# Attention score and value pipeline regrouped into two-key-block windows, with a new PSUM bank map, a deeper probability ring and a rescheduled main loop

A Trainium2 kernel in raw Bass for eight cores, reviewed for correctness before it was run.

## The reference

~~~python
import numpy as np
import jax
import jax.numpy as jnp
def _softmax(x, axis=-1):
    return jax.nn.softmax(x, axis=axis)
def _gelu(x):
    return jax.nn.gelu(x, approximate=True)
def _silu(x):
    return jax.nn.silu(x)
def _sigmoid(x):
    return jax.nn.sigmoid(x)
def _layernorm(x, axis=-1, eps=1e-5):
    m = jnp.mean(x, axis=axis, keepdims=True)
    v = jnp.var(x, axis=axis, keepdims=True)
    return (x - m) / jnp.sqrt(v + eps)
def _scatter_add(tgt, idx, src, axis=0):
    return tgt.at[idx].add(src)
def _segment_sum(src, seg, n):
    return jax.ops.segment_sum(src, seg, n)
kernel_name = 'mk_seq_postln_d1_jaxref_1024_1cb6d5'
def setup_inputs(seed: int = 0):
    np.random.seed(seed)
    _w = jnp.asarray
    def _L0_attn_setup():
        import jax, jax.numpy as jnp
        import numpy as np
        NUM_HEADS = 16
        key = jax.random.key(seed)
        kx, kq, kk, kv = jax.random.split(key, 4)
        N, S, D = (2, 4096, 1024)
        scale = 1.0 / np.sqrt(D)
        x = jax.random.normal(kx, (N, S, D), dtype=jnp.float32)
        Wq = jax.random.normal(kq, (D, D), dtype=jnp.float32) * scale
        Wk = jax.random.normal(kk, (D, D), dtype=jnp.float32) * scale
        Wv = jax.random.normal(kv, (D, D), dtype=jnp.float32) * scale
        return {'x': x, 'Wq': Wq, 'Wk': Wk, 'Wv': Wv}
    _L0_attn_in = _L0_attn_setup()
    def _L0_ffn_setup():
        import jax, jax.numpy as jnp
        import numpy as np
        HIDDEN = 1024
        NUM_EXPERTS = 16
        TOP_K = 6
        EPS = 1e-10
        key = jax.random.key(seed)
        k1, k2, k3, k4 = jax.random.split(key, 4)
        tokens = jax.random.normal(k1, (4, 2048, HIDDEN), dtype=jnp.float32)
        bound = 1.0 / np.sqrt(HIDDEN)
        router_w = jax.random.uniform(k2, (NUM_EXPERTS, HIDDEN), jnp.float32, -bound, bound)
        router_b = jax.random.uniform(k3, (NUM_EXPERTS,), jnp.float32, -bound, bound)
        expert_w = jax.random.normal(k4, (NUM_EXPERTS, HIDDEN, HIDDEN), dtype=jnp.float32) / np.sqrt(HIDDEN)
        return {'tokens': tokens, 'router_w': router_w, 'router_b': router_b, 'expert_w': expert_w}
    _L0_ffn_in = _L0_ffn_setup()
    _d = {
        "L0_attn_x": _L0_attn_in["x"],
        "L0_attn_Wq": _L0_attn_in["Wq"],
        "L0_attn_Wk": _L0_attn_in["Wk"],
        "L0_attn_Wv": _L0_attn_in["Wv"],
        "L0_ffn_router_w": _L0_ffn_in["router_w"],
        "L0_ffn_router_b": _L0_ffn_in["router_b"],
        "L0_ffn_expert_w": _L0_ffn_in["expert_w"],
    }
    _x0 = _d["L0_attn_x"]
    _d["L0_attn_x"] = jax.random.normal(jax.random.fold_in(jax.random.key(seed), 1), (4, 4096, 1024), dtype=_x0.dtype)
    del _x0
    return _d
def reference(L0_attn_x, L0_attn_Wq, L0_attn_Wk, L0_attn_Wv, L0_ffn_router_w, L0_ffn_router_b, L0_ffn_expert_w):
    def _L0_attn_ref(x, Wq, Wk, Wv):
        import jax, jax.numpy as jnp
        import numpy as np
        NUM_HEADS = 16
        N, S, D = x.shape
        H = NUM_HEADS
        hd = D // H
        q = (x @ Wq.T).reshape(N, S, H, hd).transpose(0, 2, 1, 3)
        k = (x @ Wk.T).reshape(N, S, H, hd).transpose(0, 2, 1, 3)
        v = (x @ Wv.T).reshape(N, S, H, hd).transpose(0, 2, 1, 3)
        energy = jnp.einsum('nhqd,nhkd->nhqk', q, k)
        attn = jax.nn.softmax(energy / jnp.sqrt(jnp.float32(hd)), axis=3)
        out = jnp.einsum('nhql,nhld->nhqd', attn, v)
        return out.transpose(0, 2, 1, 3).reshape(N, S, D)
    def _L0_ffn_ref(tokens, router_w, router_b, expert_w):
        import jax, jax.numpy as jnp
        import numpy as np
        HIDDEN = 1024
        NUM_EXPERTS = 16
        TOP_K = 6
        EPS = 1e-10
        B, S, H = tokens.shape
        E = expert_w.shape[0]
        T = B * S
        logits = jnp.einsum('bsh,eh->bse', tokens, router_w) + router_b
        probs = jax.nn.softmax(logits, axis=-1)
        top_p, top_i = jax.lax.top_k(probs, TOP_K)
        top_p = top_p / (jnp.sum(top_p, axis=-1, keepdims=True) + EPS)
        x = tokens.reshape(T, H)
        flat_i = top_i.reshape(T, TOP_K)
        flat_p = top_p.reshape(T, TOP_K)
        gate = jnp.zeros((T, E), dtype=flat_p.dtype)
        gate = gate.at[jnp.arange(T)[:, None], flat_i].add(flat_p)
        acc = jnp.maximum(jnp.sum(gate, axis=-1), EPS)
        out = jnp.zeros_like(x)
        for e in range(E):
            out = out + x @ expert_w[e] * gate[:, e:e + 1]
        out = (out / acc[:, None]).reshape(B, S, H)
        out = out + EPS * jnp.sum(top_p, axis=-1, keepdims=True)
        return out
    x = L0_attn_x
    x = _layernorm(x + _L0_attn_ref(x, L0_attn_Wq, L0_attn_Wk, L0_attn_Wv), axis=-1)
    x = _layernorm(x + _L0_ffn_ref(x, L0_ffn_router_w, L0_ffn_router_b, L0_ffn_expert_w), axis=-1)
    return x
~~~

## The kernel before

This version failed with a data race:

~~~text
PsumBankConflict: PSUM bank conflict (core 0): PE WRITE(s_PS) and the earlier PE WRITE(s_PS) both use PSUM bank 0, partitions 0-31, and nothing orders them: the earlier instruction is PE instruction #49 and engine PE is only synchronized with PE instructions through #48. PSUM collision: two Tensor Engine matmuls from different row tiles (stationary operands at SBUF partitions 0 and 64, tiling mode 64x128) write the same PSUM bank quadrant (partitions 0-127 and 0-127) without ordering. The PE array runs different row tiles of one tiling mode concurrently; on trn2 this is NRT error 1004 (PSUM_COLLISION) at 4 or more fp32 columns per matmul and silently wrong sums at 1-2 columns. Order the two with a semaphore wait, or put them on different banks. (neuron-cc's scheduler fences such pairs, in a pass concourse does not run; Tile serializes the accesses to each PSUM bank.)
Prior Instruction I-208 :  PE Matmult out=[dt.float32@s_PS_set:[[4096, 128], [1, 256]]] in=[dt.bfloat16@s_KV_set+16640:[[20736, 64], [1, 256]], dt.bfloat16@s_KV_set:[[20736, 64], [1, 128]]] start_tensor_calc=True stop_tensor_calc=True tile_size=(64, 128) tile_position=(0, 0) 
Current Instruction I-211 :  PE Matmult out=[dt.float32@s_PS_set+256:[[4096, 128], [1, 256]]] in=[dt.bfloat16@s_KV_set+1343744:[[20736, 64], [1, 256]], dt.bfloat16@s_KV_set+1327232:[[20736, 64], [1, 128]]] start_tensor_calc=True stop_tensor_calc=True tile_size=(64, 128) tile_position=(64, 0) 
~~~

~~~python
import numpy as np
import ml_dtypes
import concourse.bass as bass
import concourse.mybir as mybir
from concourse.bass_utils import run_bass_kernel_spmd
dt = mybir.dt
AF = mybir.ActivationFunctionType
ALU = mybir.AluOpType
AX = mybir.AxisListType
BF16 = ml_dtypes.bfloat16
D = 1024
SQ = 4096
TOK = 2048
NE = 16
CH = 8
NPAIR = 8
NSEC = SQ // 512
NKC = SQ // 128
NQB = TOK // 256
NT = TOK // 128
NUNIT = NPAIR * NQB * NKC
NGRP = (NUNIT + 2) // 3
EPS_LN = 1e-5
EPS_MOE = 1e-10
VW = 66
RING = 4
FIRST = 11
MM512 = 216.0
class Line:
    def __init__(self, sem):
        self.sem = sem
        self.n = 0
        self.fns = []
        self.passed = {}
    def do(self, fn):
        self.fns.append(fn)
    def tick(self, fn):
        self.n += 1
        self.fns.append(lambda e: fn(e).then_inc(self.sem, 1))
        return (self.sem, self.n)
    def wait(self, token):
        if token is None:
            return
        sem, v = token
        if self.passed.get(id(sem), 0) >= v:
            return
        self.passed[id(sem)] = v
        self.fns.append(lambda e: e.wait_ge(sem, v))
def build():
    nc = bass.Bass("TRN2", target_bir_lowering=False)
    d_xs = nc.dram_tensor("xs", [NSEC, 128, 4096], dt.float32, kind="ExternalInput").ap()
    d_xtm = nc.dram_tensor("xtm", [TOK, D], dt.float32, kind="ExternalInput").ap()
    d_wp = nc.dram_tensor("wp", [NPAIR, 128, 3072], dt.float32, kind="ExternalInput").ap()
    d_rw = nc.dram_tensor("rw", [128, CH * NE], dt.float32, kind="ExternalInput").ap()
    d_rb = nc.dram_tensor("rb", [128, 2 * NE], dt.float32, kind="ExternalInput").ap()
    d_ew = nc.dram_tensor("ew", [NE, 128, CH * D], dt.float32, kind="ExternalInput").ap()
    d_idb = nc.dram_tensor("idb", [128, 128], dt.bfloat16, kind="ExternalInput").ap()
    d_y = nc.dram_tensor("y", [TOK, D], dt.float32, kind="ExternalOutput").ap()
    cms = []
    def alloc(name, shape, dtype, psum=False):
        cm = nc.psum_tensor(name, shape, dtype) if psum else nc.sbuf_tensor(name, shape, dtype)
        cms.append(cm)
        return cm.__enter__()
    def mksem(name):
        cm = nc.semaphore(name)
        cms.append(cm)
        return cm.__enter__()
    idb = alloc("s_idb", [128, 128], dt.bfloat16)
    rwb = alloc("s_rwb", [128, CH * NE], dt.bfloat16)
    rb2 = alloc("s_rb2", [128, 2 * NE], dt.float32)
    XT = alloc("s_XT", [128, NSEC * 4096], dt.bfloat16)
    ACC = alloc("s_ACC", [128, NT * D], dt.float32)
    KV = alloc("s_KV", [128, 2 * (SQ + NKC * 2 * VW + TOK)], dt.bfloat16)
    WP = alloc("s_WP", [128, 2 * 3072], dt.bfloat16)
    PR = alloc("s_PR", [128, RING * 1536], dt.bfloat16)
    X1B = alloc("s_X1B", [128, 2 * D], dt.bfloat16)
    OB = alloc("s_OB", [128, 2 * 264], dt.float32)
    TMP = alloc("s_TMP", [128, 256], dt.float32)
    RZ = alloc("s_RZ", [128, 4], dt.float32)
    GT = alloc("s_GT", [128, NT * NE], dt.float32)
    EP2 = alloc("s_EP2", [128, NT], dt.float32)
    ST = alloc("s_ST", [128, 12], dt.float32)
    MV = alloc("s_MV", [128, NT * 2], dt.float32)
    LV = alloc("s_LV", [128, NT], dt.float32)
    RS = alloc("s_RS", [128, NT], dt.float32)
    LG = alloc("s_LG", [128, 32], dt.float32)
    EX = alloc("s_EX", [128, 32], dt.float32)
    SL = alloc("s_SL", [128, 32], dt.float32)
    M8 = alloc("s_M8", [128, 16], dt.float32)
    SM = alloc("s_SM", [128, 20], dt.float32)
    PS = alloc("s_PS", [128, 4096], dt.float32, psum=True)
    def bank(i, w=512):
        return PS[:, i * 512: i * 512 + w]
    def kt_buf(c):
        return KV[:, (c % 2) * SQ: (c % 2 + 1) * SQ]
    VOFF = 2 * SQ
    VSZ = NKC * 2 * VW
    def v_buf(c):
        return KV[:, VOFF + (c % 2) * VSZ: VOFF + (c % 2 + 1) * VSZ]
    QOFF = VOFF + 2 * VSZ
    def q_buf(c):
        return KV[:, QOFF + (c % 2) * TOK: QOFF + (c % 2 + 1) * TOK]
    def w_buf(c, m):
        o = (c % 2) * 3072 + m * 1024
        return WP[:, o: o + 1024]
    def xsec(s):
        return XT[:, s * 4096: (s + 1) * 4096]
    def acc(t, lo=0, hi=D):
        return ACC[:, t * D + lo: t * D + hi]
    X1T = XT[:, 0:NT * D]
    EWB = [XT[:, 16384:24576], XT[:, 24576:32768], KV[:, 0:8192], KV[:, 8192:16384]]
    gC = mksem("gC")
    gX = [mksem(f"gX{s}") for s in range(NSEC)]
    gW = [mksem("gW0"), mksem("gW1")]
    gE = [mksem(f"gE{i}") for i in range(4)]
    yA = [mksem(f"yA{i}") for i in range(NQB)]
    yO = mksem("yO")
    T = Line(mksem("tS"))
    V = Line(mksem("vS"))
    S = Line(mksem("sS"))
    G = Line(mksem("pS"))
    Y = Line(mksem("yS"))
    def load(line, dst, src, sem):
        line.do(lambda e: e.dma_start(out=dst, in_=src).then_inc(sem, 16))
    def vdrain():
        V.do(lambda v: v.drain())
    w_tok = {}
    x_tok = {}
    def load_w(c, gate=None):
        G.wait(gate)
        load(G, WP[:, (c % 2) * 3072: (c % 2 + 1) * 3072], d_wp[c], gW[c % 2])
        w_tok[c] = (gW[c % 2], 16 * (c // 2 + 1))
    load_w(0)
    for s in range(NSEC):
        load(G, xsec(s), d_xs[s], gX[s])
        x_tok[s] = (gX[s], 16)
    load_w(1)
    load(G, rwb[:, :], d_rw, gC)
    load(G, idb[:, :], d_idb, gC)
    load(G, rb2[:, :], d_rb, gC)
    const_tok = (gC, 48)
    x0_tok = {}
    Y.wait(x_tok[NSEC - 2])
    for t in range(NT):
        load(Y, acc(t), d_xtm[t * 128:(t + 1) * 128, :], yA[t // 2])
        x0_tok[t // 2] = (yA[t // 2], 32)
    V.do(lambda v: v.memset(KV[:, VOFF:VOFF + 2 * VSZ], 1.0))
    vdrain()
    free = {b: [] for b in range(8)}
    fill_banks = [[3, 4, 5, 7]]
    fu = [0]
    k_tok, q_tok, v_tok = {}, {}, {}
    unfinished = [False]
    def claim(b):
        for tok in free[b]:
            T.wait(tok)
    def fill_bank():
        b = fill_banks[0][fu[0] % len(fill_banks[0])]
        fu[0] += 1
        claim(b)
        return b
    def unit_kq(c, s, m):
        b = fill_bank()
        T.wait(w_tok[c])
        T.wait(x_tok[s])
        for dc in range(CH):
            def mm(t, dc=dc):
                return t.matmul(bank(b), w_buf(c, m)[:, dc * 128:(dc + 1) * 128],
                                xsec(s)[:, dc * 512:(dc + 1) * 512],
                                start=(dc == 0), stop=(dc == CH - 1))
            unfinished[0] = dc < CH - 1
            if dc < CH - 1:
                T.do(mm)
            else:
                done = T.tick(mm)
            if dc < CH - 1:
                yield MM512
        V.wait(done)
        dst = (kt_buf(c) if m == 0 else q_buf(c))[:, s * 512:(s + 1) * 512]
        tok = V.tick(lambda v: v.tensor_copy(dst, bank(b)))
        free[b] = [tok]
        (k_tok if m == 0 else q_tok)[(c, s)] = tok
        yield MM512
    def unit_v(c, s):
        b = fill_bank()
        T.wait(w_tok[c])
        T.wait(x_tok[s])
        for tt in range(4):
            for dc in range(CH):
                def mm(t, dc=dc, tt=tt):
                    return t.matmul(
                        PS[:, b * 512 + tt * 128: b * 512 + (tt + 1) * 128],
                        xsec(s)[:, dc * 512 + tt * 128: dc * 512 + (tt + 1) * 128],
                        w_buf(c, 2)[:, dc * 128:(dc + 1) * 128],
                        start=(dc == 0), stop=(dc == CH - 1))
                if (tt, dc) != (3, CH - 1):
                    T.do(mm)
                else:
                    done = T.tick(mm)
                unfinished[0] = (tt, dc) != (3, CH - 1)
                if dc % 4 == 3 and unfinished[0]:
                    yield MM512
        V.wait(done)
        dst = v_buf(c).rearrange("p (k h w) -> p k h w", h=2, w=VW)[:, s * 4:(s + 1) * 4, :, 0:64]
        src = bank(b).rearrange("p (k h w) -> p k h w", h=2, w=64)
        tok = V.tick(lambda v: v.tensor_copy(dst, src))
        free[b] = [tok]
        v_tok[(c, s)] = tok
        yield MM512
    def run(unit):
        for _ in unit:
            pass
    act = {}
    pending = []
    credit = [0.0]
    def fill(ns):
        credit[0] = min(credit[0] + ns, 5 * MM512)
        while pending and credit[0] >= MM512 / 2:
            cost = next(pending[0], None)
            if cost is None:
                pending.pop(0)
                continue
            credit[0] -= cost
            if not unfinished[0]:
                break
    def settle():
        while unfinished[0]:
            next(pending[0])
    def need(table, key):
        while key not in table:
            if next(pending[0], None) is None:
                pending.pop(0)
        return table[key]
    def split(j):
        c, r = divmod(j, NQB * NKC)
        qb, kc = divmod(r, NKC)
        return c, qb, kc
    def units(g):
        return range(3 * g, min(3 * g + 3, NUNIT))
    def block_at(i, h):
        k = 2 * i + h
        return (k % 3) * 512 + (k // 3) * 256
    def slot_of(g):
        return 0 if g < FIRST else g % 2
    def scores(g):
        base = slot_of(g) * 1536
        for b in range(3):
            claim(slot_of(g) * 3 + b)
        for i, j in enumerate(units(g)):
            c, qb, kc = split(j)
            T.wait(need(k_tok, (c, kc // 4)))
            T.wait(need(q_tok, (c, qb // 2)))
            for h in range(2):
                def mm(t, h=h, i=i, c=c, qb=qb, kc=kc):
                    rows = slice(h * 64, (h + 1) * 64)
                    o = base + block_at(i, h)
                    return t.matmul(PS[:, o:o + 256],
                                    kt_buf(c)[rows, kc * 128:(kc + 1) * 128],
                                    q_buf(c)[rows, qb * 256:(qb + 1) * 256],
                                    start=True, stop=True, tile_position=(h * 64, 0))
                if j == units(g)[-1] and h == 1:
                    done = T.tick(mm)
                else:
                    T.do(mm)
        S.wait(done)
        act[g] = S.tick(lambda s: s.activation(
            PR[:, (g % RING) * 1536:(g % RING + 1) * 1536],
            PS[:, base:base + 1536], AF.Exp, bias=-3.0, scale=0.125))
        for b in range(3):
            free[slot_of(g) * 3 + b] = [act[g]]
    def values(j):
        g, i = divmod(j, 3)
        c, qb, kc = split(j)
        T.wait(act[g])
        T.wait(need(v_tok, (c, kc // 4)))
        if kc == 0:
            claim(6)
        for h in range(2):
            for q in range(2):
                def mm(t, h=h, q=q):
                    o = 6 * 512 + (h * 2 + q) * VW
                    p = (g % RING) * 1536 + block_at(i, h) + q * 128
                    return t.matmul(PS[:, o:o + 65], PR[:, p:p + 128],
                                    v_buf(c)[:, (kc * 2 + h) * VW: (kc * 2 + h) * VW + 65],
                                    start=(kc == 0 and h == 0 and q == 0), stop=(kc == NKC - 1),
                                    skip_group_check=True)
                if kc == NKC - 1 and h == 1 and q == 1:
                    epilogue(c, qb, T.tick(mm))
                else:
                    T.do(mm)
    epi_tok = {}
    def epilogue(c, qb, done):
        ob = OB[:, (qb % 2) * 264:(qb % 2 + 1) * 264]
        V.wait(done)
        tok = V.tick(lambda v: v.tensor_copy(ob, bank(6, 264)))
        free[6] = [tok]
        epi_tok[(c, qb)] = tok
        V.wait(x0_tok[qb])
        o = ob.rearrange("p (h q w) -> p h q w", h=2, w=VW)
        rz = RZ[:, :].rearrange("p (h q) -> p h q", h=2)
        tmp = TMP[:, :].rearrange("p (h q w) -> p h q w", h=2, w=64)
        a = ACC[:, qb * 2 * D:(qb + 1) * 2 * D].rearrange("p (q w) -> p q w", q=2)
        vdrain()
        V.do(lambda v: v.reciprocal(rz, o[:, :, :, 64]))
        vdrain()
        for h in range(2):
            V.do(lambda v, h=h: v.tensor_tensor(
                tmp[:, h], o[:, h, :, 0:64],
                rz[:, h].unsqueeze(2).to_broadcast([128, 2, 64]), ALU.mult))
        vdrain()
        for h in range(2):
            lo = (2 * c + h) * 64
            V.do(lambda v, h=h, lo=lo: v.tensor_tensor(
                a[:, :, lo:lo + 64], tmp[:, h], a[:, :, lo:lo + 64], ALU.add))
    x1_tok, x1t_tok, gate_tok, mv_tok, rs_tok = {}, {}, {}, {}, {}
    def mv(t, k):
        return MV[:, t * 2 + k: t * 2 + k + 1]
    def stats(t):
        vdrain()
        for k in range(2):
            V.do(lambda v, k=k: v.bn_stats(ST[:, k * 6:(k + 1) * 6], acc(t, k * 512, (k + 1) * 512)))
        vdrain()
        mv_tok[t] = V.tick(lambda v: v.bn_aggr(MV[:, t * 2: t * 2 + 2], ST[:, :]))
    def rstd(t, n):
        S.wait(mv_tok[t + n - 1])
        var = MV[:, t * 2:(t + n) * 2].rearrange("p (i k) -> p i k", k=2)[:, :, 1]
        S.do(lambda s: s.activation(LV[:, t:t + n], var, AF.Ln, bias=eps_ap[:, :], scale=1.0))
        S.do(lambda s: s.drain())
        tok = S.tick(lambda s: s.activation(RS[:, t:t + n], LV[:, t:t + n], AF.Exp,
                                            bias=0.0, scale=-0.5))
        for i in range(n):
            rs_tok[t + i] = tok
    eps_ap = alloc("s_eps", [128, 1], dt.float32)
    V.do(lambda v: v.memset(eps_ap[:, :], EPS_LN))
    def x1b(t):
        return X1B[:, (t % 2) * D:(t % 2 + 1) * D]
    def normal1(t):
        V.wait(rs_tok[t])
        V.wait(x1t_tok.get(t - 2))
        V.do(lambda v: v.tensor_scalar(x1b(t), acc(t), mv(t, 0), RS[:, t:t + 1],
                                       ALU.subtract, ALU.mult))
        x1_tok[t] = V.tick(lambda v: v.tensor_scalar(acc(t), acc(t), mv(t, 0), RS[:, t:t + 1],
                                                     ALU.subtract, ALU.mult))
    def turn1(t, half):
        T.wait(x1_tok[t])
        T.wait(const_tok)
        b = fill_bank()
        for cc in range(4):
            def mm(t_, cc=cc):
                d0 = (half * 4 + cc) * 128
                return t_.matmul(PS[:, b * 512 + cc * 128: b * 512 + (cc + 1) * 128],
                                 x1b(t)[:, d0:d0 + 128], idb[:, :], start=True, stop=True)
            if cc < 3:
                T.do(mm)
            else:
                done = T.tick(mm)
        V.wait(done)
        dst = X1T[:, t * D + half * 512: t * D + (half + 1) * 512]
        x1t_tok[t] = V.tick(lambda v: v.tensor_copy(dst, bank(b)))
        free[b] = [x1t_tok[t]]
    lg_tok = {}
    def logits(qb):
        b = fill_bank()
        T.wait(x1t_tok[qb * 2 + 1])
        for i in range(2):
            t = qb * 2 + i
            for dc in range(CH):
                def mm(t_, t=t, i=i, dc=dc):
                    return t_.matmul(PS[:, b * 512 + i * NE: b * 512 + (i + 1) * NE],
                                     X1T[:, t * D + dc * 128: t * D + (dc + 1) * 128],
                                     rwb[:, dc * NE:(dc + 1) * NE],
                                     start=(dc == 0), stop=(dc == CH - 1))
                if (i, dc) != (1, CH - 1):
                    T.do(mm)
                else:
                    done = T.tick(mm)
        V.wait(done)
        V.wait(const_tok)
        free[b] = [V.tick(lambda v: v.tensor_tensor(LG[:, :], bank(b, 2 * NE), rb2[:, :], ALU.add))]
        l3 = LG[:, :].rearrange("p (i e) -> p i e", i=2)
        vdrain()
        V.do(lambda v: v.reduce_max(SM[:, 0:2], l3, axis=AX.X))
        vdrain()
        lg_tok[qb] = V.tick(lambda v: v.tensor_tensor(
            l3, l3, SM[:, 0:2].unsqueeze(2).to_broadcast([128, 2, NE]), ALU.subtract))
    ex_tok = {}
    def router_exp(qb):
        S.wait(lg_tok[qb])
        ex_tok[qb] = S.tick(lambda s: s.activation(EX[:, :], LG[:, :], AF.Exp, bias=0.0, scale=1.0))
    def gating(qb):
        V.wait(ex_tok[qb])
        e3 = EX[:, :].rearrange("p (i e) -> p i e", i=2)
        s3 = SL[:, :].rearrange("p (i e) -> p i e", i=2)
        m3 = M8[:, :].rearrange("p (i k) -> p i k", i=2)
        def sm(k):
            return SM[:, k * 2:(k + 1) * 2]
        def wide(ap):
            return ap.unsqueeze(2).to_broadcast([128, 2, NE])
        V.do(lambda v: v.reduce_sum(sm(1), e3, axis=AX.X))
        for i in range(2):
            V.do(lambda v, i=i: v.max(M8[:, i * 8:(i + 1) * 8], EX[:, i * NE:(i + 1) * NE]))
        vdrain()
        V.do(lambda v: v.reciprocal(sm(2), sm(1)))
        V.do(lambda v: v.reduce_sum(sm(3), m3[:, :, 0:6], axis=AX.X))
        V.do(lambda v: v.tensor_tensor(s3, e3, m3[:, :, 5:6].to_broadcast([128, 2, NE]), ALU.is_ge))
        vdrain()
        V.do(lambda v: v.tensor_tensor(sm(4), sm(3), sm(2), ALU.mult))
        vdrain()
        V.do(lambda v: v.tensor_scalar(sm(5), sm(4), EPS_MOE, None, ALU.add))
        vdrain()
        V.do(lambda v: v.reciprocal(sm(6), sm(5)))
        vdrain()
        V.do(lambda v: v.tensor_tensor(sm(7), sm(4), sm(6), ALU.mult))
        V.do(lambda v: v.tensor_tensor(sm(8), sm(2), sm(6), ALU.mult))
        vdrain()
        V.do(lambda v: v.tensor_scalar(EP2[:, qb * 2:(qb + 1) * 2], sm(7), EPS_MOE, None, ALU.mult))
        V.do(lambda v: v.tensor_scalar(sm(9), sm(7), EPS_MOE, None, ALU.max))
        vdrain()
        V.do(lambda v: v.reciprocal(sm(1), sm(9)))
        vdrain()
        V.do(lambda v: v.tensor_tensor(sm(3), sm(8), sm(1), ALU.mult))
        vdrain()
        V.do(lambda v: v.tensor_tensor(e3, e3, wide(sm(3)), ALU.mult))
        vdrain()
        g3 = GT[:, qb * 32:(qb + 1) * 32].rearrange("p (i e) -> p i e", i=2)
        gate_tok[qb] = V.tick(lambda v: v.tensor_tensor(g3, s3, e3, ALU.mult))
        vdrain()
    e_tok = {}
    mm_end = {}
    eps_tok = {}
    early = set()
    def load_e(e, gate=None):
        G.wait(gate)
        load(G, EWB[e % 4], d_ew[e], gE[e % 4])
        e_tok[e] = (gE[e % 4], 16 * (e // 4 + 1))
    def gcol(e, t):
        return GT[:, t * NE + e: t * NE + e + 1]
    def expert_early(e, t):
        T.wait(e_tok[e])
        T.wait(x1t_tok[t])
        early.add((e, t))
        for jh in range(2):
            b = fill_bank()
            for dc in range(CH):
                def mm(t_, dc=dc, jh=jh, b=b):
                    return t_.matmul(bank(b), X1T[:, t * D + dc * 128: t * D + (dc + 1) * 128],
                                     EWB[e % 4][:, dc * D + jh * 512: dc * D + (jh + 1) * 512],
                                     start=(dc == 0), stop=(dc == CH - 1))
                unfinished[0] = dc < CH - 1
                if dc < CH - 1:
                    T.do(mm)
                else:
                    done = T.tick(mm)
                if dc < CH - 1:
                    yield MM512
            V.wait(done)
            a = acc(t, jh * 512, (jh + 1) * 512)
            free[b] = [V.tick(lambda v, a=a, b=b: v.scalar_tensor_tensor(
                a, bank(b), gcol(e, t), a, ALU.mult, ALU.add))]
            if jh == 1:
                eps_due.append((t, free[b][0]))
            yield MM512
    eps_due = []
    def add_eps(t, after):
        S.wait(after)
        eps_tok[t] = S.tick(lambda s: s.activation(acc(t), acc(t), AF.Identity,
                                                   bias=EP2[:, t:t + 1], scale=1.0))
    slots = [0]
    nslots = [3]
    def expert(e, t):
        i = slots[0] % nslots[0]
        slots[0] += 1
        o = i * 1024
        claim(2 * i)
        claim(2 * i + 1)
        T.wait(e_tok[e])
        T.wait(x1t_tok[t])
        for jh in range(2):
            for dc in range(CH):
                def mm(t_, dc=dc, jh=jh):
                    return t_.matmul(PS[:, o + jh * 512: o + (jh + 1) * 512],
                                     X1T[:, t * D + dc * 128: t * D + (dc + 1) * 128],
                                     EWB[e % 4][:, dc * D + jh * 512: dc * D + (jh + 1) * 512],
                                     start=(dc == 0), stop=(dc == CH - 1))
                if (jh, dc) != (1, CH - 1):
                    T.do(mm)
                else:
                    done = T.tick(mm)
        mm_end[e] = done
        V.wait(done)
        V.wait(gate_tok[t // 2])
        V.wait(eps_tok.get(t))
        tok = V.tick(lambda v: v.scalar_tensor_tensor(
            acc(t), PS[:, o:o + 1024], gcol(e, t), acc(t), ALU.mult, ALU.add))
        free[2 * i] = free[2 * i + 1] = [tok]
        if e == 0:
            add_eps(t, tok)
    def normal2(t):
        V.wait(rs_tok[t])
        o_tok = V.tick(lambda v: v.tensor_scalar(acc(t), acc(t), mv(t, 0), RS[:, t:t + 1],
                                                 ALU.subtract, ALU.mult))
        Y.wait(o_tok)
        load(Y, d_y[t * 128:(t + 1) * 128, :], acc(t), yO)
    later = {}
    def at(g, fn):
        later.setdefault(g, []).append(fn)
    def proj_units(c):
        return [u for s in range(NSEC) for u in
                ([unit_kq(c, s, 0), unit_v(c, s)] + ([unit_kq(c, s, 1)] if s < NQB // 2 else []))]
    last0 = (NPAIR - 1) * NQB * NKC
    for qb in range(NQB - 1):
        base = (last0 + (qb + 1) * NKC) // 3 + 3
        for i in range(2):
            t = qb * 2 + i
            at(base + 1 + i, lambda t=t: stats(t))
            at(base + 4 + i, lambda t=t: normal1(t))
            at(base + 6 + 2 * i, lambda t=t: turn1(t, 0))
            at(base + 7 + 2 * i, lambda t=t: turn1(t, 1))
        at(base + 3, lambda qb=qb: rstd(qb * 2, 2))
        at(base + 11, lambda qb=qb: logits(qb))
        at(base + 12, lambda qb=qb: router_exp(qb))
        at(base + 13, lambda qb=qb: gating(qb))
        at(base + 14, lambda qb=qb: pending.extend(
            expert_early(0, t) for t in (qb * 2, qb * 2 + 1)))
    pending.extend(proj_units(0))
    per_pair = NQB * NKC
    todo = []
    for g in range(NGRP):
        if g == FIRST:
            settle()
            fill_banks[0] = [7]
        c = split(3 * g)[0]
        for j in units(g):
            if j % per_pair == 64 and c == 0:
                while pending:
                    run(pending.pop(0))
                pending.extend(proj_units(1))
            if j % per_pair == 16 and 0 < c < NPAIR - 1:
                pending.extend(proj_units(c + 1))
        scores(g)
        todo.extend(units(g))
        fresh = False
        while todo and todo[0] // 3 <= g - 2:
            j = todo[0]
            if j % NKC == 0 and fresh:
                break
            if j % NKC == 0 and j // 3 > g - 3 and g > 4:
                break
            values(todo.pop(0))
            fresh = j % NKC == NKC - 1
        fill(470.0 if c == 0 else 440.0)
        for fn in later.pop(g, []):
            settle()
            fn()
        nxt = split(min(3 * g + 3, NUNIT - 1))[0]
        if nxt != c and nxt < NPAIR:
            for unit in list(pending):
                run(unit)
            pending.clear()
        if nxt != c:
            if nxt + 1 < NPAIR:
                load_w(nxt + 1, (T.sem, T.n))
            else:
                load_e(0, (T.sem, T.n))
                load_e(1)
    while todo:
        values(todo.pop(0))
    att_end = (T.sem, T.n)
    load_e(2, att_end)
    load_e(3)
    settle()
    rest = list(pending)
    pending.clear()
    for unit in rest:
        run(unit)
    for g in sorted(later):
        for fn in later.pop(g):
            fn()
    for unit in pending:
        run(unit)
    pending.clear()
    for t, tok in eps_due:
        add_eps(t, tok)
    head = [(e, t) for e in range(2) for t in range(14) if (e, t) not in early]
    def ahead():
        if head:
            expert(*head[0])
            early.add(head.pop(0))
    stats(14)
    stats(15)
    rstd(14, 2)
    ahead()
    normal1(14)
    normal1(15)
    ahead()
    for t in (14, 15):
        turn1(t, 0)
        ahead()
        turn1(t, 1)
    ahead()
    logits(7)
    router_exp(7)
    ahead()
    gating(7)
    ahead()
    nslots[0] = 4
    for e in range(NE):
        for t in range(NT):
            if (e, t) in early:
                continue
            expert(e, t)
            if e == NE - 1:
                stats(t)
                rstd(t, 1)
                if t > 0:
                    normal2(t - 1)
        if e == 1:
            load_e(4, mm_end[0])
        if e + 3 < NE and e >= 2:
            load_e(e + 3, mm_end[e - 1])
    normal2(NT - 1)
    Y.wait((yO, 16 * NT))
    G.wait((yO, 16 * NT))
    with nc.Block() as block:
        @block.sync
        def _(e):
            for fn in Y.fns:
                fn(e)
        @block.gpsimd
        def _(e):
            for fn in G.fns:
                fn(e)
        @block.tensor
        def _(e):
            for fn in T.fns:
                fn(e)
        @block.vector
        def _(e):
            for fn in V.fns:
                fn(e)
        @block.scalar
        def _(e):
            for fn in S.fns:
                fn(e)
    for cm in cms[::-1]:
        cm.__exit__(None, None, None)
    return nc
_NC = None
def kernel(L0_attn_x, L0_attn_Wq, L0_attn_Wk, L0_attn_Wv,
           L0_ffn_router_w, L0_ffn_router_b, L0_ffn_expert_w):
    global _NC
    x = np.ascontiguousarray(np.asarray(L0_attn_x, dtype=np.float32))
    def by_pair(w):
        wt = np.asarray(w, np.float32).T.reshape(CH, 128, NPAIR, 128)
        return wt.transpose(2, 1, 0, 3)
    wp = np.ascontiguousarray(np.stack(
        [by_pair(L0_attn_Wk), by_pair(L0_attn_Wq), by_pair(L0_attn_Wv)], axis=2
    ).reshape(NPAIR, 128, 3072))
    rw = np.ascontiguousarray(np.asarray(L0_ffn_router_w, np.float32).T.reshape(
        CH, 128, NE).transpose(1, 0, 2).reshape(128, CH * NE))
    rb = np.ascontiguousarray(np.broadcast_to(
        np.tile(np.asarray(L0_ffn_router_b, np.float32), 2), (128, 2 * NE)))
    ew = np.ascontiguousarray(np.asarray(L0_ffn_expert_w, np.float32).reshape(
        NE, CH, 128, D).transpose(0, 2, 1, 3).reshape(NE, 128, CH * D))
    idb = np.eye(128, dtype=BF16)
    in_maps = []
    for core in range(8):
        n, h = core // 2, core % 2
        own = x[n, h * TOK:(h + 1) * TOK]
        other = x[n, (1 - h) * TOK:(2 - h) * TOK]
        xa = np.concatenate([own, other], axis=0).reshape(NSEC, 512, CH, 128)
        in_maps.append({
            "xs": np.ascontiguousarray(xa.transpose(0, 3, 2, 1).reshape(NSEC, 128, 4096)),
            "xtm": np.ascontiguousarray(own),
            "wp": wp, "rw": rw, "rb": rb, "ew": ew, "idb": idb,
        })
    if _NC is None:
        _NC = build()
    res = run_bass_kernel_spmd(_NC, in_maps, core_ids=list(range(8)))
    out = np.concatenate([r["y"] for r in res.results], axis=0)
    return out.reshape(4, SQ, D)
~~~

## The change

The score stage now works in windows of two key blocks by two heads. Each head of a pair has its own PSUM bank, so the two 64-row matmul tiles can run side by side and never share a bank. One exponential covers a 1024-column window, and a six-slot ring of probabilities feeds value matmuls that trail by about two windows. Projection units, the layernorm and router steps and the early expert work are rescheduled by window pair around this loop.

~~~diff
--- before.py
+++ after.py
@@ -17,15 +17,14 @@
 NSEC = SQ // 512
 NKC = SQ // 128
 NQB = TOK // 256
 NT = TOK // 128
-NUNIT = NPAIR * NQB * NKC
-NGRP = (NUNIT + 2) // 3
+WPB = NKC // 2
+NWIN = NPAIR * NQB * WPB
 EPS_LN = 1e-5
 EPS_MOE = 1e-10
 VW = 66
-RING = 4
-FIRST = 11
+RING = 6
 MM512 = 216.0
 class Line:
     def __init__(self, sem):
         self.sem = sem
@@ -71,9 +70,9 @@
     XT = alloc("s_XT", [128, NSEC * 4096], dt.bfloat16)
     ACC = alloc("s_ACC", [128, NT * D], dt.float32)
     KV = alloc("s_KV", [128, 2 * (SQ + NKC * 2 * VW + TOK)], dt.bfloat16)
     WP = alloc("s_WP", [128, 2 * 3072], dt.bfloat16)
-    PR = alloc("s_PR", [128, RING * 1536], dt.bfloat16)
+    PR = alloc("s_PR", [128, RING * 1024], dt.bfloat16)
     X1B = alloc("s_X1B", [128, 2 * D], dt.bfloat16)
     OB = alloc("s_OB", [128, 2 * 264], dt.float32)
     TMP = alloc("s_TMP", [128, 256], dt.float32)
     RZ = alloc("s_RZ", [128, 4], dt.float32)
@@ -146,9 +145,9 @@
         x0_tok[t // 2] = (yA[t // 2], 32)
     V.do(lambda v: v.memset(KV[:, VOFF:VOFF + 2 * VSZ], 1.0))
     vdrain()
     free = {b: [] for b in range(8)}
-    fill_banks = [[3, 4, 5, 7]]
+    fill_banks = [[4, 5, 7]]
     fu = [0]
     k_tok, q_tok, v_tok = {}, {}, {}
     unfinished = [False]
     def claim(b):
@@ -230,65 +229,60 @@
         while key not in table:
             if next(pending[0], None) is None:
                 pending.pop(0)
         return table[key]
-    def split(j):
-        c, r = divmod(j, NQB * NKC)
-        qb, kc = divmod(r, NKC)
-        return c, qb, kc
-    def units(g):
-        return range(3 * g, min(3 * g + 3, NUNIT))
-    def block_at(i, h):
-        k = 2 * i + h
-        return (k % 3) * 512 + (k // 3) * 256
-    def slot_of(g):
-        return 0 if g < FIRST else g % 2
-    def scores(g):
-        base = slot_of(g) * 1536
-        for b in range(3):
-            claim(slot_of(g) * 3 + b)
-        for i, j in enumerate(units(g)):
-            c, qb, kc = split(j)
-            T.wait(need(k_tok, (c, kc // 4)))
-            T.wait(need(q_tok, (c, qb // 2)))
+    def split(n):
+        c, r = divmod(n, NQB * WPB)
+        qb, w = divmod(r, WPB)
+        return c, qb, 2 * w
+    def slot_of(n):
+        return n % 2 if n < WPB else n % 3
+    def scores(n):
+        c, qb, kc = split(n)
+        i = slot_of(n)
+        claim(2 * i)
+        claim(2 * i + 1)
+        T.wait(need(k_tok, (c, kc // 4)))
+        T.wait(need(q_tok, (c, qb // 2)))
+        for k in range(2):
             for h in range(2):
-                def mm(t, h=h, i=i, c=c, qb=qb, kc=kc):
+                def mm(t, h=h, k=k):
                     rows = slice(h * 64, (h + 1) * 64)
-                    o = base + block_at(i, h)
+                    o = (2 * i + h) * 512 + k * 256
                     return t.matmul(PS[:, o:o + 256],
-                                    kt_buf(c)[rows, kc * 128:(kc + 1) * 128],
+                                    kt_buf(c)[rows, (kc + k) * 128:(kc + k + 1) * 128],
                                     q_buf(c)[rows, qb * 256:(qb + 1) * 256],
                                     start=True, stop=True, tile_position=(h * 64, 0))
-                if j == units(g)[-1] and h == 1:
+                if (k, h) == (1, 1):
                     done = T.tick(mm)
                 else:
                     T.do(mm)
         S.wait(done)
-        act[g] = S.tick(lambda s: s.activation(
-            PR[:, (g % RING) * 1536:(g % RING + 1) * 1536],
-            PS[:, base:base + 1536], AF.Exp, bias=-3.0, scale=0.125))
-        for b in range(3):
-            free[slot_of(g) * 3 + b] = [act[g]]
-    def values(j):
-        g, i = divmod(j, 3)
-        c, qb, kc = split(j)
-        T.wait(act[g])
+        act[n] = S.tick(lambda s: s.activation(
+            PR[:, (n % RING) * 1024:(n % RING + 1) * 1024],
+            PS[:, i * 1024:(i + 1) * 1024], AF.Exp, bias=-3.0, scale=0.125))
+        free[2 * i] = free[2 * i + 1] = [act[n]]
+    def values(n):
+        c, qb, kc = split(n)
+        T.wait(act[n])
         T.wait(need(v_tok, (c, kc // 4)))
         if kc == 0:
             claim(6)
-        for h in range(2):
-            for q in range(2):
-                def mm(t, h=h, q=q):
-                    o = 6 * 512 + (h * 2 + q) * VW
-                    p = (g % RING) * 1536 + block_at(i, h) + q * 128
-                    return t.matmul(PS[:, o:o + 65], PR[:, p:p + 128],
-                                    v_buf(c)[:, (kc * 2 + h) * VW: (kc * 2 + h) * VW + 65],
-                                    start=(kc == 0 and h == 0 and q == 0), stop=(kc == NKC - 1),
-                                    skip_group_check=True)
-                if kc == NKC - 1 and h == 1 and q == 1:
-                    epilogue(c, qb, T.tick(mm))
-                else:
-                    T.do(mm)
+        for k in range(2):
+            for h in range(2):
+                for q in range(2):
+                    def mm(t, h=h, q=q, k=k):
+                        o = 6 * 512 + (h * 2 + q) * VW
+                        p = (n % RING) * 1024 + h * 512 + k * 256 + q * 128
+                        v0 = ((kc + k) * 2 + h) * VW
+                        return t.matmul(PS[:, o:o + 65], PR[:, p:p + 128],
+                                        v_buf(c)[:, v0:v0 + 65],
+                                        start=(kc + k == 0 and h == 0 and q == 0),
+                                        stop=(kc + k == NKC - 1), skip_group_check=True)
+                    if kc + k == NKC - 1 and h == 1 and q == 1:
+                        epilogue(c, qb, T.tick(mm))
+                    else:
+                        T.do(mm)
     epi_tok = {}
     def epilogue(c, qb, done):
         ob = OB[:, (qb % 2) * 264:(qb % 2 + 1) * 264]
         V.wait(done)
@@ -506,61 +500,56 @@
         later.setdefault(g, []).append(fn)
     def proj_units(c):
         return [u for s in range(NSEC) for u in
                 ([unit_kq(c, s, 0), unit_v(c, s)] + ([unit_kq(c, s, 1)] if s < NQB // 2 else []))]
-    last0 = (NPAIR - 1) * NQB * NKC
+    per_pair = NQB * WPB
+    last0 = (NPAIR - 1) * per_pair
     for qb in range(NQB - 1):
-        base = (last0 + (qb + 1) * NKC) // 3 + 3
+        base = (last0 + (qb + 1) * WPB) // 2 + 2
         for i in range(2):
             t = qb * 2 + i
-            at(base + 1 + i, lambda t=t: stats(t))
-            at(base + 4 + i, lambda t=t: normal1(t))
-            at(base + 6 + 2 * i, lambda t=t: turn1(t, 0))
-            at(base + 7 + 2 * i, lambda t=t: turn1(t, 1))
-        at(base + 3, lambda qb=qb: rstd(qb * 2, 2))
-        at(base + 11, lambda qb=qb: logits(qb))
-        at(base + 12, lambda qb=qb: router_exp(qb))
-        at(base + 13, lambda qb=qb: gating(qb))
-        at(base + 14, lambda qb=qb: pending.extend(
+            at(base + i, lambda t=t: stats(t))
+            at(base + 3 + i, lambda t=t: normal1(t))
+            at(base + 5 + i, lambda t=t: turn1(t, 0))
+            at(base + 6 + i, lambda t=t: turn1(t, 1))
+        at(base + 2, lambda qb=qb: rstd(qb * 2, 2))
+        at(base + 8, lambda qb=qb: logits(qb))
+        at(base + 9, lambda qb=qb: router_exp(qb))
+        at(base + 10, lambda qb=qb: gating(qb))
+        at(base + 11, lambda qb=qb: pending.extend(
             expert_early(0, t) for t in (qb * 2, qb * 2 + 1)))
     pending.extend(proj_units(0))
-    per_pair = NQB * NKC
     todo = []
-    for g in range(NGRP):
-        if g == FIRST:
+    for m in range(NWIN // 2):
+        n = 2 * m
+        c = n // per_pair
+        r = n % per_pair
+        if n == WPB:
             settle()
             fill_banks[0] = [7]
-        c = split(3 * g)[0]
-        for j in units(g):
-            if j % per_pair == 64 and c == 0:
-                while pending:
-                    run(pending.pop(0))
-                pending.extend(proj_units(1))
-            if j % per_pair == 16 and 0 < c < NPAIR - 1:
-                pending.extend(proj_units(c + 1))
-        scores(g)
-        todo.extend(units(g))
-        fresh = False
-        while todo and todo[0] // 3 <= g - 2:
-            j = todo[0]
-            if j % NKC == 0 and fresh:
-                break
-            if j % NKC == 0 and j // 3 > g - 3 and g > 4:
-                break
+        if r == WPB * 2 and c == 0:
+            while pending:
+                run(pending.pop(0))
+            pending.extend(proj_units(1))
+        if r == 8 and 0 < c < NPAIR - 1:
+            pending.extend(proj_units(c + 1))
+        for k in range(2):
+            scores(n + k)
+            todo.append(n + k)
+        ended = False
+        while todo and todo[0] <= n - 2 and not (ended and todo[0] % WPB == 0):
+            ended = todo[0] % WPB == WPB - 1
             values(todo.pop(0))
-            fresh = j % NKC == NKC - 1
-        fill(470.0 if c == 0 else 440.0)
-        for fn in later.pop(g, []):
+        fill(720.0 if c == 0 else 620.0)
+        for fn in later.pop(m, []):
             settle()
             fn()
-        nxt = split(min(3 * g + 3, NUNIT - 1))[0]
-        if nxt != c and nxt < NPAIR:
+        if r == per_pair - 2 and c < NPAIR - 1:
             for unit in list(pending):
                 run(unit)
             pending.clear()
-        if nxt != c:
-            if nxt + 1 < NPAIR:
-                load_w(nxt + 1, (T.sem, T.n))
+            if c + 2 < NPAIR:
+                load_w(c + 2, (T.sem, T.n))
             else:
                 load_e(0, (T.sem, T.n))
                 load_e(1)
     while todo:
@@ -572,10 +561,10 @@
     rest = list(pending)
     pending.clear()
     for unit in rest:
         run(unit)
-    for g in sorted(later):
-        for fn in later.pop(g):
+    for m in sorted(later):
+        for fn in later.pop(m):
             fn()
     for unit in pending:
         run(unit)
     pending.clear()
~~~

## The check

The check is the build for the chip, then a run in the instruction-level simulator with its race detector on. The run must end, and the outputs must be finite and agree with the reference within bounds. The ways it can end:

A. it passes
B. a data race: two accesses to the same memory (SBUF, PSUM or DRAM) that nothing orders, a PSUM bank conflict among them
C. a semaphore race: a wait that different increments can meet, or an increment or clear that is not ordered with a wait and can change what the wait sees
D. deadlock or hang: instructions wait on each other for ever, whether the build finds the cycle, the simulator stops, or the run times out
E. NaN or inf turns up in an output or on the way
F. wrong values: finite, but they differ from the reference by more than the check allows
G. a read of memory that was never written or still holds another tile's data, or an access out of bounds
H. the build refuses the kernel: no space, an operand or instruction that the hardware rules do not allow, or a check of the builder such as low-precision accumulation
I. the chip stops the program with an error

## The review, before the run

**PSUM banks of the scores (the earlier fault).** The output is `o = (2 * i + h) * 512 + k * 256`. Head 0 (row tile 0) writes only banks 0, 2 and 4. Head 1 (row tile 64) writes only banks 1, 3 and 5. No bank ever receives both row tiles, whatever the order. The PSUM page of the Trainium skill names two row tiles in one bank × quadrant as the colliding case, and that pairing is gone. The `k=0` and `k=1` blocks use disjoint columns, and each starts and stops its own group.

**Slot reuse.** `claim(2 * i)` and `claim(2 * i + 1)` wait for `act[n]` of the slot's previous window.
- Window 15 uses slot 1. Window 16 has 16 % 3 = 1 and waits for `act[15]`.
- Window 17 is the first in slot 2 (banks 4 and 5). `settle()` at `n == WPB` closes any open unit, `fill_banks[0] = [7]` follows, and the claims wait for the last VectorE copies.
- Window 18 takes slot 0 and waits for `act[14]`.

**Bank 6.** The only start is at `kc + k == 0 and h == 0 and q == 0`; the other three blocks find cleared bits and overwrite. `claim(6)` waits for the epilogue copy of the previous block. The `ended` test stops the loop before the next block's first window.

**Bank 7.** Each unit claims it. The `later` functions run after `settle()`, so no half-finished accumulation group is open there.

**Probability ring.** Normally iteration n retires windows n-3 and n-2.
- At a boundary such as n=18, only window 15 retires, leaving 16 to 19.
- Iteration 20 then writes windows 20 and 21 into slots 2 and 3, last held by 14 and 15. Both were already read.
- ScalarE waits for the score tick, which follows those value matmuls on the in-order TensorE. Six slots are exactly enough.
- Offsets agree: PSUM holds `h*512 + k*256`, and `p` reads the same plus `q*128`.

**K, Q, V and weight buffers.**
- Projections for pair c+1 start at r=8, after the last values of pair c-1 at r=2. VectorE's copies wait for a later TensorE tick.
- r=8, 32 and 126 are all even, so the step of two reaches them.
- `load_w(c + 2, (T.sem, T.n))` overwrites weights whose units are done.
- At c=6 the expert loads overwrite sections 4 to 7 of `XT` after every pair-7 unit has been emitted.

**Token coverage.** A window starts at an even `kc`, so `kc // 4` holds for both key blocks. `need` cannot empty `pending`: all units of the next pair run at r=126.

**Late schedule.** Block qb of the last pair ends in iteration `base - 1`, so `stats` at `base` follows its epilogue. `logits`, `router_exp` and `gating` fall at base+8 to base+10, and the next block's `logits` at base+16, so LG, EX and SM do not overlap. `normal1(t+2)` comes after `turn1(t, 1)`. For qb=6, base is 506; entries past 511 run in the sorted leftover loop.

**Deadlock and semaphores.** Every wait names a token already emitted, so the waits follow one acyclic emission order. Each compute semaphore has one incrementing engine. Shared DMA semaphores are waited at full totals or gated between uses.

**Space and closures.** `PR` remains 6144 bf16 columns, so SBUF use does not grow. `n`, `i`, `c`, `qb` and `kc` are locals of each call, and loop variables are bound as defaults. Removed helpers have no remaining users.

**Least trusted place.** `tensor_copy(ob, bank(6, 264))` reads four padding columns (65, 131, 197, 263) that no matmul writes. Those NaNs reach OB, but the arithmetic uses only columns 0:64 and 64 of each block, so they cannot reach `y`. A per-instruction NaN check would object.

A second doubt is routing from bf16 logits: near-ties at the sixth expert can flip. The change does not affect that numeric path. The exponential's bias of -3 cancels in the normalisation.

A 83%, B 4%, C 1%, D 2%, E 3%, F 4%, G 2%, H 1%, I 0%.

Forecast: A

## The result

The version read memory that it had not written, or went out of bounds.

~~~text
RuntimeError: Attempt to read data for psum tensor s_PS (id: 1) accessed memory that's partially uninitialized
~~~

## The repair

A later version passed the same check. Against the failing version:

~~~diff
--- before.py
+++ after.py
@@ -286,7 +286,9 @@
     def epilogue(c, qb, done):
         ob = OB[:, (qb % 2) * 264:(qb % 2 + 1) * 264]
         V.wait(done)
-        tok = V.tick(lambda v: v.tensor_copy(ob, bank(6, 264)))
+        tok = V.tick(lambda v: v.tensor_copy(
+            ob.rearrange("p (g w) -> p g w", w=VW)[:, :, 0:65],
+            bank(6, 264).rearrange("p (g w) -> p g w", w=VW)[:, :, 0:65]))
         free[6] = [tok]
         epi_tok[(c, qb)] = tok
         V.wait(x0_tok[qb])
~~~

## Why

**The fault.** Bank 6 holds four accumulation blocks, one for each pair of `h` and `q`. They lie `VW = 66` columns apart: `o = 6 * 512 + (h * 2 + q) * VW`. Each value matmul writes `PS[:, o:o + 65]`, which is columns 0 to 64 of its block. Columns 65, 131, 197 and 263 of the bank are padding that no value matmul writes.

The epilogue then copies the whole span with `V.tick(lambda v: v.tensor_copy(ob, bank(6, 264)))`. Of its 264 columns, 260 are written and 4 are not. That is what "partially uninitialized" on `s_PS` describes.

**Nothing else fills the gaps first.** Scores use banks 0 to 5. Projection units take `[4, 5, 7]`, and later `[7]`. `expert` reaches bank 6 only with `nslots[0] = 4`, after attention. The only memset aimed at this layout goes to the V buffers in `KV`, not to `PS`. The start flag on the first matmul does not help: by the PSUM page of the Trainium skill it clears written-bits over the bank, not data.

**Order of events.** The first block ends with window 15, where `kc = 30` and `k = 1` give `kc + k == NKC - 1`. Its value matmuls are emitted in the iteration with `n = 18`, and the last one calls `epilogue(0, 0, ...)`. VectorE waits for that tick, then reads the 264 columns.

**Other reads of `PS` do not fit.** The K, Q and V copies read 512 columns, all written. The exponential reads 1024, written as four blocks of 256. `turn1` copies four blocks of 128, and `logits` reads two of 16. `expert_early` reads 512 and `expert` 1024, both fully written.

**An old line, newly reached.** The change did not touch this copy. The earlier version stopped on a bank conflict inside its first score group: the two outputs sit at columns 0 and 256, and the second uses key block 1. An epilogue comes only after key block 31, so that run never got to it. Curing the bank conflict let the run go further.

**The repair.** Viewing `bank(6, 264)` as `p g w` and taking `[:, :, 0:65]` leaves out the four padding columns, so every element read has been written. That source slice is the cure. The matching slice on `ob` gives both operands one shape and leaves the padding in `OB` unwritten. This is safe because later lines read only `o[:, :, :, 64]` and `o[:, h, :, 0:64]`. The diff has no other lines, and the version with it passed.

The repair removes the undefined read itself and does not hide it. It does not alter any value that reaches `y`, since the padding was never used in arithmetic.

**What is not settled.** The message names neither an instruction nor a column. The place follows from the tensor it names, the widths and the repair.

## On a chip

Probably only the checker objects: by the PSUM page of the Trainium skill, PSUM keeps whatever earlier work left, or reads 0.0 in a fresh process, so the copy would bring stale padding into `OB`. After the copy the code never uses those columns, so `y` would not change; no chip run is shown.

## The review in hindsight

The review found the cause and chose another letter. Its least trusted place was this copy, with the four columns named correctly, yet it forecast A and gave G 2%.

The step that went wrong is "but the arithmetic uses only columns 0:64 and 64 of each block, so they cannot reach `y`". That is true of the result. It was taken as an answer to a different question, whether the read itself is allowed. The next sentence, "A per-instruction NaN check would object", considered only a check on values. The tool refused the read before any value mattered.

The widths alone show the breach: 65 columns written, a pitch of 66, and 264 read from a bank whose padding nothing initialises. The earlier report would also have shown that the earlier version's run had not tested the old copy, because that version stopped in its first score group, ahead of every epilogue.

The treatment of the score banks, the six-slot ring and the late schedule was borne out: the repaired version passed with those lines unchanged.

## What to carry to other kernels

Where a matmul writes fewer columns than the pitch between its blocks, compare the written width with the width of the copy that evacuates the bank. Here a read of unwritten PSUM stopped the simulated run although the arithmetic never uses the bytes, so "it cannot reach the output" does not close the doubt. When a change cures an early failure, review the unchanged code after that point as new, because the failed run may never have executed it.
